# Sandwich-normed quantized-weight attention followed by a top-two mixture-of-experts feed-forward block

A Trainium2 kernel in Tile, and a series of changes to it. Each change is traced through the code, then its result is given.

The first half normalises `x` and splits it into high and low fp16 parts. It then runs 16 heads by 16 query tiles in one flat loop over `g`: scores go to PSUM, softmax runs on the scalar and vector engines, probabilities are transposed by DMA into `PT` tiles, and `pv_part` trails by `LAG = 6` iterations. Head outputs go to the DRAM tiles `ot_d`. The tail calls `out_proj` per block of 512 tokens for the output projection, two norms, the router and the transposed operands `xT` and `cT`. `ffn` then runs 11 chunks over all experts, with `out_proj(2)` and `out_proj(3)` called from inside `ffn(0)` and `ffn(1)` at `c == 4`. Tile supplies the semaphores and grants slots per tag, so data dependencies and slot releases order the engines.

## The inputs

The reference program's inputs, by name, type and shape:

~~~text
L0_attn_x: float32 [1, 2048, 256]
L0_attn_wq_codes: float32 [256, 2048]
L0_attn_wq_scales: float32 [8, 2048]
L0_attn_bq: float32 [2048]
L0_attn_wk_codes: float32 [256, 2048]
L0_attn_wk_scales: float32 [8, 2048]
L0_attn_bk: float32 [2048]
L0_attn_wv_codes: float32 [256, 2048]
L0_attn_wv_scales: float32 [8, 2048]
L0_attn_bv: float32 [2048]
L0_attn_wo_codes: float32 [2048, 256]
L0_attn_wo_scales: float32 [64, 256]
L0_attn_bo: float32 [256]
L0_ffn_Wr: float32 [256, 8]
L0_ffn_Wg: float32 [8, 256, 176]
L0_ffn_Wu: float32 [8, 256, 176]
L0_ffn_Wd: float32 [8, 176, 256]
~~~

## The kernel

This version passes the check below.

~~~python
from contextlib import ExitStack
import concourse.bass as bass
import concourse.tile as tile
from concourse import bass_isa, mybir
from concourse.masks import make_identity
from concourse._compat import with_exitstack
F32 = mybir.dt.float32
F32R = mybir.dt.float32r
BF = mybir.dt.bfloat16
HP = mybir.dt.float16
I32 = mybir.dt.int32
U32 = mybir.dt.uint32
AF = mybir.ActivationFunctionType
ALU = mybir.AluOpType
AX = mybir.AxisListType
PSUM = bass.MemoryType.PSUM
DRAM = bass.MemoryType.DRAM
S = 2048
D = 256
NH = 16
F = NH * 128
NT = S // 128
E = 8
I = 176
EI = E * I
NCH = EI // 128
EPS = 1e-5
ISQ = 1.0 / 128.0 ** 0.5
XS = 1024.0
PS = 16384.0
@with_exitstack
def sandwich(
    ctx: ExitStack,
    tc: tile.TileContext,
    x: bass.AP,
    wq_codes: bass.AP,
    wq_scales: bass.AP,
    bq: bass.AP,
    wk_codes: bass.AP,
    wk_scales: bass.AP,
    bk: bass.AP,
    wv_codes: bass.AP,
    wv_scales: bass.AP,
    bv: bass.AP,
    wo_codes: bass.AP,
    wo_scales: bass.AP,
    bo: bass.AP,
    wr: bass.AP,
    wg: bass.AP,
    wu: bass.AP,
    wd: bass.AP,
    sel: bass.AP,
    out: bass.AP,
):
    nc = tc.nc
    const = ctx.enter_context(tc.tile_pool(name="const", bufs=1))
    dram = ctx.enter_context(tc.tile_pool(name="dram", bufs=1, space=DRAM))
    ot_d = [dram.tile([128, NH, 2, 512], HP, name=f"ot_d{b}") for b in range(4)]
    nhalf = const.tile([128, 4], F32)
    nc.gpsimd.memset(nhalf, -0.5)
    bqT = const.tile([128, NH], F32)
    bkT = const.tile([128, NH], F32)
    sig = const.tile([128, 4], F32)
    def rstd_of(mv, n, pool):
        v = pool.tile([128, n], F32, name="ln_v")
        nc.vector.tensor_scalar(v, mv[:, :, 1], EPS, None, ALU.add)
        r = pool.tile([128, n], F32, name="ln_r")
        nc.gpsimd.tensor_tensor(r, v, nhalf[:, :n], ALU.pow)
        return r
    small = ctx.enter_context(tc.tile_pool(name="small", bufs=4))
    attn_ctx = ExitStack()
    xpool = attn_ctx.enter_context(tc.tile_pool(name="xT", bufs=1))
    xnT = xpool.tile([128, NT, 4, 128], HP)
    wpool = attn_ctx.enter_context(tc.tile_pool(name="w", bufs=2))
    stage = attn_ctx.enter_context(tc.tile_pool(name="stage", bufs=1))
    def load_w(g, which, stage):
        codes, scales = {
            "q": (wq_codes, wq_scales),
            "k": (wk_codes, wk_scales),
            "v": (wv_codes, wv_scales),
        }[which]
        cols = bass.ts(g, 512)
        sc = stage.tile([128, 2, 512], F32, name="st_s")
        sv = scales.rearrange("(kc b) n -> b kc n", b=4)
        for b in range(4):
            nc.gpsimd.dma_start(
                out=sc[32 * b : 32 * b + 32],
                in_=sv[b : b + 1, :, cols].to_broadcast([32, 2, 512]),
            )
        cd = stage.tile([128, 2, 512], F32, name="st_c")
        nc.gpsimd.dma_start(
            out=cd, in_=codes.rearrange("(kc p) n -> p kc n", p=128)[:, :, cols]
        )
        if which == "v":
            nc.gpsimd.tensor_scalar(sc, sc, sig[:, 1:2], 1.0, ALU.mult, ALU.mult)
        else:
            nc.gpsimd.tensor_scalar(sc, sc, 1.0 / XS, 1.0, ALU.mult, ALU.mult)
        w = wpool.tile([128, 2, 512], BF, name="w" + which)
        nc.gpsimd.tensor_tensor(w, cd, sc, ALU.mult)
        return w
    W = {}
    def get_w(g, pool):
        if g < NH // 4 and g not in W:
            W[g] = {w: load_w(g, w, pool) for w in ("k", "q", "v")}
    psS = attn_ctx.enter_context(tc.tile_pool(name="psS", bufs=3, space=PSUM))
    psA = attn_ctx.enter_context(tc.tile_pool(name="psA", bufs=1, space=PSUM))
    kqv = attn_ctx.enter_context(tc.tile_pool(name="kqv", bufs=2))
    soft = attn_ctx.enter_context(tc.tile_pool(name="soft", bufs=2))
    with tc.tile_pool(name="start", bufs=2) as st:
        smax = st.tile([128, 128], F32, bufs=1)
        nc.scalar.dma_start(
            out=smax, in_=wv_scales.rearrange("b (c n) -> (b c) n", n=128)
        )
        xv = x.rearrange("b (c t p) d -> p (b c) t d", p=128, t=4)
        xts = []
        for c in range(4):
            xt = st.tile([128, 4, D], F32, name="xt")
            nc.sync.dma_start(out=xt, in_=xv[:, c])
            xts.append(xt)
            if c == 0:
                nc.scalar.dma_start(out=bqT, in_=bq.rearrange("(h p) -> p h", p=128))
                nc.scalar.dma_start(out=bkT, in_=bk.rearrange("(h p) -> p h", p=128))
                sm = st.tile([128, 4], F32, bufs=1)
                nc.vector.tensor_reduce(sm[:, 0:1], smax, AX.X, ALU.max)
                nc.vector.tensor_scalar(sm[:, 1:2], sm[:, 0:1], 1e-30, None, ALU.max)
                nc.gpsimd.partition_all_reduce(
                    sm[:, 2:3], sm[:, 1:2], 128, bass_isa.ReduceOp.max
                )
                nc.vector.tensor_scalar(
                    sm.bitcast(I32)[:, 3:4],
                    sm.bitcast(I32)[:, 2:3],
                    0x7F800000,
                    None,
                    ALU.bitwise_and,
                )
                nc.vector.tensor_scalar(
                    sig[:, 2:3], sm[:, 3:4], 0.125, None, ALU.mult
                )
                nc.vector.reciprocal(sig[:, 0:1], sig[:, 2:3])
                nc.vector.tensor_scalar(
                    sig[:, 1:2], sig[:, 0:1], 1.0 / XS, None, ALU.mult
                )
            mv = st.tile([128, 4, 2], F32, name="mv")
            for t in range(4):
                bs = st.tile([128, 6], F32, name="bs", bufs=4)
                nc.vector.bn_stats(bs, xt[:, t, :])
                nc.vector.bn_aggr(mv[:, t, :], bs)
            r = rstd_of(mv, 4, st)
            r2 = st.tile([128, 4], F32, name="r2")
            nc.vector.tensor_scalar(r2, r, XS, None, ALU.mult)
            xn = st.tile([128, 4, D], F32, name="xn")
            for t in range(4):
                nc.vector.tensor_scalar(
                    xn[:, t, :], xt[:, t, :], mv[:, t, 0:1], r2[:, t : t + 1],
                    ALU.subtract, ALU.mult,
                )
            xhl = st.tile([128, 4, 2, D], HP, name="xhl")
            nc.scalar.copy(xhl[:, :, 0, :], xn)
            nc.vector.tensor_tensor(xhl[:, :, 1, :], xn, xhl[:, :, 0, :], ALU.subtract)
            nc.sync.dma_start_transpose(
                out=xnT[:, 4 * c : 4 * c + 4].rearrange("p t j q -> p (t j) q"),
                in_=xhl.rearrange("p t l d -> p (t l d)"),
            )
        get_w(0, st)
    pt = attn_ctx.enter_context(tc.tile_pool(name="pt", bufs=2))
    K = {}
    Q = {}
    V = {}
    def proj_qk(which, h, b):
        w = W[h // 4][which]
        bias = (bqT if which == "q" else bkT)[:, h : h + 1]
        ps = psA.tile([128, 512], F32, name="pj")
        col = bass.ts(h % 4, 128)
        n = 0
        for kc in range(2):
            for hl in range(2):
                nc.tensor.matmul(
                    ps, w[:, kc, col], xnT[:, 4 * b : 4 * b + 4, hl * 2 + kc, :],
                    start=(n == 0), stop=(n == 3),
                )
                n += 1
        t = kqv.tile([128, 2, 512], F32R, name=which + "T", bufs=8 if which == "k" else 2)
        nc.scalar.activation(t[:, 0, :], ps, AF.Identity, bias=bias)
        nc.vector.scalar_tensor_tensor(
            t[:, 1, :], ps, bias, t[:, 0, :].bitcast(F32), ALU.add, ALU.subtract
        )
        (Q if which == "q" else K)[(h, b)] = t
    def proj_v(p, t0, n):
        w = W[p // 2]["v"]
        col = bass.ts(p % 2, 256)
        ps = psA.tile([128, 512], F32, name="pj")
        for j in range(n):
            i = 0
            for kc in range(2):
                for hl in range(2):
                    nc.tensor.matmul(
                        ps[:, bass.ts(j, 256)], xnT[:, t0 + j, hl * 2 + kc, :],
                        w[:, kc, col], start=(i == 0), stop=(i == 3),
                    )
                    i += 1
        if t0 % 4 == 0:
            V[(p, t0 // 4)] = kqv.tile([128, 2, 4, 256], HP, name="v", bufs=7)
        v = V[(p, t0 // 4)]
        sl = slice(t0 % 4, t0 % 4 + n)
        psv = ps[:, : n * 256].rearrange("p (t d) -> p t d", d=256)
        nc.scalar.copy(v[:, 0, sl, :], psv)
        nc.vector.tensor_tensor(v[:, 1, sl, :], psv, v[:, 0, sl, :], ALU.subtract)
    PT = {}
    def scores_half(h, t, half, m):
        q = Q[(h, t // 4)]
        qc = bass.ts(t % 4, 128)
        s = psS.tile([128, 2, 512], F32, name="s")
        for j in range(2):
            k = K[(h, 2 * half + j)]
            nc.tensor.matmul(s[:, j, :], q[:, 0, qc], k[:, 0, :], start=True, stop=False)
            nc.tensor.matmul(s[:, j, :], q[:, 0, qc], k[:, 1, :], start=False, stop=False)
        for j in range(2):
            k = K[(h, 2 * half + j)]
            nc.tensor.matmul(s[:, j, :], q[:, 1, qc], k[:, 0, :], start=False, stop=True)
        nc.vector.tensor_reduce(
            m[:, half : half + 1], s.rearrange("p a b -> p (a b)"), AX.X, ALU.max
        )
        return s
    def negmax(m):
        nc.vector.tensor_scalar(
            m[:, 2:3], m[:, 0:1], m[:, 1:2], -ISQ, ALU.max, ALU.mult
        )
    def softmax(h, t, ss, m):
        p = soft.tile([128, S], F32, name="p")
        for half in range(2):
            nc.scalar.activation(
                p[:, bass.ts(half, 1024)], ss[half].rearrange("p a b -> p (a b)"),
                AF.Exp, bias=m[:, 2:3], scale=ISQ, accum_out=m[:, 3 + half : 4 + half],
            )
        return p
    def high_part(h, t, m, p):
        nc.vector.tensor_scalar(
            m[:, 5:6], m[:, 3:4], m[:, 4:5], 1.0 / PS, ALU.add, ALU.mult
        )
        nc.vector.reciprocal(m[:, 6:7], m[:, 5:6])
        hl = soft.tile([128, 2, S], HP, name="hl")
        nc.scalar.activation(hl[:, 0, :], p, AF.Copy, scale=m[:, 6:7])
        if t % 4 == 0:
            PT[(h, t // 4)] = pt.tile([128, 4, 32, 128], HP, name="pt")
        nc.sync.dma_start_transpose(
            out=PT[(h, t // 4)][:, t % 4, 0:16, :], in_=hl[:, 0, :]
        )
        return hl
    def low_part(h, t, m, p, hl, half):
        c = bass.ts(half, 1024)
        nc.vector.scalar_tensor_tensor(
            hl[:, 1, c], p[:, c], m[:, 6:7], hl[:, 0, c], ALU.mult, ALU.subtract
        )
        if half == 1:
            nc.sync.dma_start_transpose(
                out=PT[(h, t // 4)][:, t % 4, 16:32, :], in_=hl[:, 1, :]
            )
    pvps = {}
    def pv_part(h, b, c0, c1):
        d = PT[(h, b)]
        if c0 == 0:
            pvps[(h, b)] = psA.tile([128, 512], F32, name="pv")
        ps = pvps[(h, b)]
        dc = bass.ts(h % 2, 128)
        for c in range(c0, c1):
            v = V[(h // 2, c // 4)]
            vh, vl = v[:, 0, c % 4, dc], v[:, 1, c % 4, dc]
            nc.tensor.matmul(ps, vh, d[:, :, c, :], start=(c == 0), stop=False)
            nc.tensor.matmul(ps, vh, d[:, :, 16 + c, :], start=False, stop=False)
            nc.tensor.matmul(ps, vl, d[:, :, c, :], start=False, stop=(c == 15))
        if c1 == 16:
            o = soft.tile([128, 2, 512], HP, name="o")
            nc.scalar.activation(o[:, 0, :], ps, AF.Copy, scale=1.0 / PS)
            nc.vector.scalar_tensor_tensor(
                o[:, 1, :], ps, 1.0 / PS, o[:, 0, :], ALU.mult, ALU.subtract
            )
            nc.gpsimd.dma_start(out=ot_d[b][:, h], in_=o)
    proj_qk("q", 0, 0)
    for b in range(4):
        proj_qk("k", 0, b)
    for u in range(2):
        proj_v(0, 2 * u, 2)
    FILL = {0: ("q", 0, 1), 2: ("k", 1, 0), 4: ("q", 0, 2), 6: ("k", 1, 1),
            8: ("q", 0, 3), 10: ("k", 1, 2), 12: ("q", 1, 0), 14: ("k", 1, 3)}
    LAG = 6
    NS = NH * NT
    prev = None
    for g in range(NS + LAG + 4):
        h, t = divmod(g, NT)
        pvb, pvq = divmod(g - LAG, 4)
        pvh, pvb = divmod(pvb, 4)
        do_pv = 0 <= g - LAG < NS
        ss = []
        if g < NS:
            m = small.tile([128, 8], F32, name="m")
            for half in range(2):
                ss.append(scores_half(h, t, half, m))
        if do_pv:
            pv_part(pvh, pvb, 4 * pvq, 4 * pvq + 4)
        if g < NS:
            negmax(m)
        if prev is not None:
            low_part(*prev, 0)
        if g < NS:
            p = softmax(h, t, ss, m)
            if t in FILL:
                kind, dh, b = FILL[t]
                if h + dh < NH:
                    proj_qk(kind, h + dh, b)
            if h == 0 and t < 6:
                proj_v(0, 4 + 2 * t, 2)
            elif h % 2 == 0 and t in (3, 5, 7, 8) and h > 0:
                proj_v(h // 2, 12 + (3, 5, 7, 8).index(t), 1)
            elif h % 2 == 0 and t in (9, 11, 13, 15) and h + 2 < NH:
                proj_v(h // 2 + 1, (t - 9) // 2, 1)
            elif h % 2 == 1 and t % 2 == 1 and h + 1 < NH:
                proj_v((h + 1) // 2, 4 + t // 2, 1)
        cur = None
        if g < NS:
            cur = (h, t, m, p, high_part(h, t, m, p))
        if prev is not None:
            low_part(*prev, 1)
        prev = cur
        if g < NS:
            if t == 8 and h % 4 == 0:
                get_w(h // 4 + 1, stage)
    attn_ctx.close()
    tw = ctx.enter_context(tc.tile_pool(name="tw", bufs=1))
    ident = tw.tile([128, 128], F32)
    make_identity(nc, ident)
    ident_h = tw.tile([128, 128], HP)
    nc.vector.tensor_copy(ident_h, ident)
    iota8 = tw.tile([128, 8], F32)
    nc.gpsimd.iota(iota8, [[1, 8]], base=0, channel_multiplier=0,
                   allow_small_or_imprecise_dtypes=True)
    crow = tw.tile([128, D], F32)
    wo = tw.tile([128, NH, D], BF)
    gw = tw.tile([128, 2, 2, EI], F32R)
    uw = tw.tile([128, 2, 2, EI], F32R)
    dw = tw.tile([128, 2, NCH, D], F32R)
    rw = tw.tile([128, 2, 2, E], F32R)
    selt = tw.tile([16, EI], HP)
    x1 = tw.tile([128, NT, D], F32)
    nc.scalar.dma_start(out=selt, in_=sel)
    p_gu = ctx.enter_context(tc.tile_pool(name="p_gu", bufs=2, space=PSUM))
    p_c = ctx.enter_context(tc.tile_pool(name="p_c", bufs=1, space=PSUM))
    p_d = ctx.enter_context(tc.tile_pool(name="p_d", bufs=1, space=PSUM))
    p_t = ctx.enter_context(tc.tile_pool(name="p_t", bufs=1, space=PSUM))
    with tc.tile_pool(name="tw0", bufs=1) as t0:
        scb = t0.tile([128, NH, D], F32)
        cdo = t0.tile([128, NH, D], F32)
        so = wo_scales.rearrange("(h b) n -> b h n", b=4)
        for b in range(4):
            nc.scalar.dma_start(
                out=scb[32 * b : 32 * b + 32],
                in_=so[b : b + 1].to_broadcast([32, NH, D]),
            )
        nc.sync.dma_start(out=cdo, in_=wo_codes.rearrange("(h p) n -> p h n", p=128))
        for hh in range(4):
            sl = slice(4 * hh, 4 * hh + 4)
            nc.vector.tensor_tensor(wo[:, sl], cdo[:, sl], scb[:, sl], ALU.mult)
        bvT = t0.tile([128, NH], F32)
        nc.scalar.dma_start(out=bvT, in_=bv.rearrange("(h p) -> p h", p=128))
        bob = t0.tile([128, D], F32)
        nc.scalar.dma_start(out=bob, in_=bo.partition_broadcast(128))
        bv3 = t0.tile([128, NH, 3], BF)
        res = t0.tile([128, 2, NH], F32)
        nc.vector.tensor_copy(bv3[:, :, 0], bvT)
        nc.vector.tensor_tensor(res[:, 0], bvT, bv3[:, :, 0], ALU.subtract)
        nc.vector.tensor_copy(bv3[:, :, 1], res[:, 0])
        nc.vector.tensor_tensor(res[:, 1], res[:, 0], bv3[:, :, 1], ALU.subtract)
        nc.vector.tensor_copy(bv3[:, :, 2], res[:, 1])
        pb = p_t.tile([128, 512], F32, name="tp")
        for h in range(NH):
            nc.tensor.matmul(
                pb[:3, :D], bv3[:, h, :], wo[:, h, :], start=(h == 0), stop=(h == NH - 1)
            )
        b3 = t0.tile([3, D], F32)
        nc.vector.tensor_copy(b3, pb[:3, :D])
        one3 = t0.tile([3, 128], F32)
        nc.gpsimd.memset(one3, 1.0)
        pb2 = p_t.tile([128, 512], F32, name="tp")
        nc.tensor.matmul(pb2[:, :D], one3, b3, start=True, stop=True)
        nc.vector.tensor_tensor(crow, pb2[:, :D], bob, ALU.add)
    with tc.tile_pool(name="tw1", bufs=1) as t1:
        for src, dst in ((wg, gw), (wu, uw)):
            stg = t1.tile([128, 2, EI], F32, name="stg")
            for kc in range(2):
                nc.scalar.dma_start(
                    out=stg[:, kc].rearrange("p (e i) -> p e i", e=E),
                    in_=src.rearrange("e (kc p) i -> kc p e i", p=128)[kc],
                )
                nc.scalar.copy(dst[:, 0, kc], stg[:, kc])
                nc.vector.tensor_tensor(
                    dst[:, 1, kc], stg[:, kc], dst[:, 0, kc].bitcast(F32), ALU.subtract
                )
        stg = t1.tile([128, NCH, D], F32, name="stg")
        nc.scalar.dma_start(
            out=stg, in_=wd.rearrange("e i d -> (e i) d").rearrange("(c p) d -> p c d", p=128)
        )
        nc.scalar.copy(dw[:, 0], stg)
        nc.vector.tensor_tensor(dw[:, 1], stg, dw[:, 0].bitcast(F32), ALU.subtract)
        rst = t1.tile([128, 2, E], F32)
        nc.scalar.dma_start(out=rst, in_=wr.rearrange("(kc p) e -> p kc e", p=128))
        nc.vector.tensor_copy(rw[:, 0], rst)
        nc.vector.tensor_tensor(rw[:, 1], rst, rw[:, 0].bitcast(F32), ALU.subtract)
    tp = ctx.enter_context(tc.tile_pool(name="tp", bufs=2))
    hpool = ctx.enter_context(tc.tile_pool(name="hp", bufs=3))
    XT = {}
    CT = {}
    def out_proj(b):
        oin = []
        for j in range(4):
            oi = tp.tile([128, 4, 2, 512], HP, name="oi", bufs=4)
            nc.sync.dma_start(out=oi, in_=ot_d[b][:, 4 * j : 4 * j + 4])
            oin.append(oi)
        xt = tp.tile([128, 4, D], F32, name="xt")
        nc.sync.dma_start(
            out=xt, in_=x.rearrange("b (c t p) d -> p (b c) t d", p=128, t=4)[:, b]
        )
        at = tp.tile([128, 4, D], F32, name="at", bufs=1)
        mv = tp.tile([128, 4, 2], F32, name="mv")
        for t in range(4):
            ps = p_t.tile([128, 512], F32, name="tp")
            n = 0
            for h in range(NH):
                for hl in range(2):
                    nc.tensor.matmul(
                        ps[:, :D], oin[h // 4][:, h % 4, hl, bass.ts(t, 128)], wo[:, h, :],
                        start=(n == 0), stop=(n == 2 * NH - 1),
                    )
                    n += 1
            nc.vector.scalar_tensor_tensor(
                at[:, t, :], ps[:, :D], sig[:, 2:3], crow, ALU.mult, ALU.add
            )
            bs = tp.tile([128, 6], F32, name="bs", bufs=4)
            nc.vector.bn_stats(bs, at[:, t, :])
            nc.vector.bn_aggr(mv[:, t, :], bs)
        r = rstd_of(mv, 4, tp)
        mv2 = tp.tile([128, 4, 2], F32, name="mv2")
        for t in range(4):
            x1t = x1[:, 4 * b + t, :]
            nc.vector.tensor_scalar(
                at[:, t, :], at[:, t, :], mv[:, t, 0:1], r[:, t : t + 1],
                ALU.subtract, ALU.mult,
            )
            nc.vector.tensor_tensor(x1t, at[:, t, :], xt[:, t, :], ALU.add)
            bs = tp.tile([128, 6], F32, name="bs", bufs=4)
            nc.vector.bn_stats(bs, x1t)
            nc.vector.bn_aggr(mv2[:, t, :], bs)
        r2 = rstd_of(mv2, 4, tp)
        xn = tp.tile([128, 4, D], F32, name="xn2", bufs=1)
        xT = tp.tile([128, 2, 2, 512], F32R, name="xT")
        for t in range(4):
            nc.vector.tensor_scalar(
                xn[:, t, :], x1[:, 4 * b + t, :], mv2[:, t, 0:1], r2[:, t : t + 1],
                ALU.subtract, ALU.mult,
            )
        for kc in range(2):
            ps = p_t.tile([128, 512], F32, name="tp")
            for t in range(4):
                nc.tensor.transpose(ps[:, bass.ts(t, 128)], xn[:, t, bass.ts(kc, 128)], ident)
            nc.scalar.copy(xT[:, 0, kc], ps)
            nc.vector.tensor_tensor(
                xT[:, 1, kc], ps, xT[:, 0, kc].bitcast(F32), ALU.subtract
            )
        XT[b] = xT
        ps = p_t.tile([128, 512], F32, name="tp")
        for t in range(4):
            n = 0
            tc_ = bass.ts(t, 128)
            for kc in range(2):
                for a, w in ((0, 0), (0, 1), (1, 0)):
                    nc.tensor.matmul(
                        ps[:, 8 * t : 8 * t + 8], xT[:, a, kc, tc_], rw[:, w, kc, :],
                        start=(n == 0), stop=(n == 5),
                    )
                    n += 1
        lg = tp.tile([128, 4, 8], F32, name="lg")
        nc.vector.tensor_copy(lg, ps[:, :32].rearrange("p (t e) -> p t e", e=8))
        mx = tp.tile([128, 4, 8], F32, name="mx")
        ix = tp.tile([128, 4, 8], U32, name="ix")
        for t in range(4):
            nc.vector.max(mx[:, t, :], lg[:, t, :])
            nc.vector.max_index(ix[:, t, :], mx[:, t, :], lg[:, t, :])
        ixf = tp.tile([128, 4, 2], F32, name="ixf")
        nc.vector.tensor_copy(ixf, ix[:, :, 0:2])
        w12 = tp.tile([128, 4, 2], F32, name="w12")
        d12 = tp.tile([128, 4, 2], F32, name="d12")
        nc.vector.tensor_tensor(d12[:, :, 0], mx[:, :, 0], mx[:, :, 1], ALU.subtract)
        nc.vector.tensor_tensor(d12[:, :, 1], mx[:, :, 1], mx[:, :, 0], ALU.subtract)
        nc.scalar.activation(w12, d12, AF.Sigmoid)
        cw = tp.tile([128, 4, 2, 8], F32, name="cw")
        chl = tp.tile([128, 4, 16], HP, name="chl")
        for t in range(4):
            for j in range(2):
                nc.vector.tensor_scalar(
                    cw[:, t, j, :], iota8, ixf[:, t, j : j + 1], w12[:, t, j : j + 1],
                    ALU.is_equal, ALU.mult,
                )
        c32 = tp.tile([128, 4, 8], F32, name="c32")
        nc.vector.tensor_tensor(c32, cw[:, :, 0, :], cw[:, :, 1, :], ALU.add)
        nc.vector.tensor_scalar(c32, c32, 4096.0, None, ALU.mult)
        nc.vector.tensor_copy(chl[:, :, 0:8], c32)
        nc.vector.tensor_tensor(chl[:, :, 8:16], c32, chl[:, :, 0:8], ALU.subtract)
        pc = p_t.tile([16, 512], HP, name="tp")
        for t in range(4):
            nc.tensor.transpose(pc[:, bass.ts(t, 128)], chl[:, t, :], ident_h)
        cT = tp.tile([16, 512], HP, name="cT")
        nc.vector.tensor_copy(cT, pc)
        CT[b] = cT
    def ffn(b, mid):
        xT, cT = XT[b], CT[b]
        dps = p_d.tile([128, 4, D], F32, name="dps")
        hs = {}
        def down(c):
            hh = hs.pop(c)
            for t in range(4):
                tc_ = bass.ts(t, 128)
                nc.tensor.matmul(dps[:, t, :], hh[:, 0, tc_], dw[:, 0, c], start=(c == 0 and t % 2 == 0), stop=False)
                nc.tensor.matmul(dps[:, t, :], hh[:, 0, tc_], dw[:, 1, c], start=False, stop=False)
                nc.tensor.matmul(dps[:, t, :], hh[:, 1, tc_], dw[:, 0, c], start=False, stop=(c == NCH - 1 and t % 2 == 1))
        for c in range(NCH):
            cs = bass.ts(c, 128)
            pss = []
            for nm, w in (("g", gw), ("u", uw)):
                ps = p_gu.tile([128, 512], F32, name=nm)
                n = 0
                for kc in range(2):
                    for a, wl in ((0, 0), (1, 0), (0, 1)):
                        nc.tensor.matmul(
                            ps, w[:, wl, kc, cs], xT[:, a, kc, :],
                            start=(n == 0), stop=(n == 5),
                        )
                        n += 1
                pss.append(ps)
            pc = p_c.tile([128, 512], F32, name="c")
            nc.tensor.matmul(pc, selt[:, cs], cT, start=True, stop=True)
            sg = hpool.tile([128, 512], F32, name="sg")
            nc.scalar.activation(sg, pss[0], AF.Sigmoid)
            cu = hpool.tile([128, 512], F32, name="cu")
            nc.scalar.copy(cu, pc)
            nc.vector.tensor_tensor(sg, sg, pss[0], ALU.mult)
            nc.vector.tensor_tensor(cu, cu, pss[1], ALU.mult)
            nc.vector.tensor_tensor(sg, sg, cu, ALU.mult)
            hh = hpool.tile([128, 2, 512], F32R, name="hh")
            nc.scalar.copy(hh[:, 0], sg)
            nc.vector.tensor_tensor(hh[:, 1], sg, hh[:, 0].bitcast(F32), ALU.subtract)
            hs[c] = hh
            if c == 4 and mid is not None:
                mid()
            if c >= 2:
                down(c - 2)
        down(NCH - 2)
        down(NCH - 1)
        y = tp.tile([128, 4, D], F32, name="y")
        nc.scalar.copy(y, dps)
        mv = tp.tile([128, 4, 2], F32, name="mv")
        for t in range(4):
            bs = tp.tile([128, 6], F32, name="bs", bufs=4)
            nc.vector.bn_stats(bs, y[:, t, :])
            nc.vector.bn_aggr(mv[:, t, :], bs)
        r = rstd_of(mv, 4, tp)
        for t in range(4):
            nc.vector.tensor_scalar(
                y[:, t, :], y[:, t, :], mv[:, t, 0:1], r[:, t : t + 1],
                ALU.subtract, ALU.mult,
            )
        nc.vector.tensor_tensor(y, y, x1[:, 4 * b : 4 * b + 4, :], ALU.add)
        nc.sync.dma_start(
            out=out.rearrange("b (c t p) d -> p (b c) t d", p=128, t=4)[:, b], in_=y
        )
    out_proj(0)
    out_proj(1)
    for b in range(4):
        ffn(b, (lambda b=b: out_proj(b + 2)) if b < 2 else None)
_INS = [
    "L0_attn_x", "L0_attn_wq_codes", "L0_attn_wq_scales", "L0_attn_bq",
    "L0_attn_wk_codes", "L0_attn_wk_scales", "L0_attn_bk",
    "L0_attn_wv_codes", "L0_attn_wv_scales", "L0_attn_bv",
    "L0_attn_wo_codes", "L0_attn_wo_scales", "L0_attn_bo",
    "L0_ffn_Wr", "L0_ffn_Wg", "L0_ffn_Wu", "L0_ffn_Wd",
]
def kernel(**inputs):
    import numpy as np
    import concourse.bacc as bacc
    from concourse.bass_utils import run_bass_kernel_spmd
    nc = bacc.Bacc("TRN2", target_bir_lowering=False, num_devices=1)
    arrays, args = {}, []
    def add(name, a):
        a = np.ascontiguousarray(a)
        arrays[name] = a
        args.append(
            nc.dram_tensor(name, a.shape, mybir.dt.from_np(a.dtype), kind="ExternalInput").ap()
        )
    for name in _INS:
        add(f"in_{name}", inputs[name])
    sel = np.zeros((16, EI), np.float16)
    for e in range(E):
        sel[e, e * I : (e + 1) * I] = 2.0 ** -12
        sel[8 + e, e * I : (e + 1) * I] = 2.0 ** -12
    add("const_sel", sel)
    args.append(nc.dram_tensor("out_0", (1, S, D), F32, kind="ExternalOutput").ap())
    with tile.TileContext(nc) as tc:
        sandwich(tc, *args)
    r = run_bass_kernel_spmd(nc, [arrays], core_ids=[0])
    return r.results[0]["out_0"]
~~~

## The check

Each version is built for the chip and then run in the instruction-level simulator with its race detector on. The run must end, and the outputs must be finite and agree with the reference within bounds. A version can fail by a data race (a PSUM bank conflict among them), a semaphore race, a deadlock, NaN or inf, wrong values, a read of memory that it has not written, or a refusal by the build. The simulator fills memory that was never written with NaN and refuses most reads of bytes that still belong to an earlier tile. Tile gives a tile its slot at its first write; tiles of one tag take their slots in the order in which the code first writes them, while other ready work may be reordered; a deadlock over slots is found when the kernel is built.

## Change 1, to the kernel above

~~~diff
--- before.py
+++ after.py
@@ -450,7 +450,7 @@
             nc.vector.bn_aggr(mv2[:, t, :], bs)
         r2 = rstd_of(mv2, 4, tp)
         xn = tp.tile([128, 4, D], F32, name="xn2", bufs=1)
-        xT = tp.tile([128, 2, 2, 512], F32R, name="xT")
+        xT = tp.tile([128, 2, 2, 512], F32R, name="xT", bufs=3)
         for t in range(4):
             nc.vector.tensor_scalar(
                 xn[:, t, :], x1[:, 4 * b + t, :], mv2[:, t, 0:1], r2[:, t : t + 1],
@@ -506,7 +506,7 @@
         pc = p_t.tile([16, 512], HP, name="tp")
         for t in range(4):
             nc.tensor.transpose(pc[:, bass.ts(t, 128)], chl[:, t, :], ident_h)
-        cT = tp.tile([16, 512], HP, name="cT")
+        cT = tp.tile([16, 512], HP, name="cT", bufs=3)
         nc.vector.tensor_copy(cT, pc)
         CT[b] = cT
     def ffn(b, mid):
@@ -602,6 +602,7 @@
     add("const_sel", sel)
     args.append(nc.dram_tensor("out_0", (1, S, D), F32, kind="ExternalOutput").ap())
     with tile.TileContext(nc) as tc:
-        sandwich(tc, *args)
+        with tc.manual_schedule():
+            sandwich(tc, *args)
     r = run_bass_kernel_spmd(nc, [arrays], core_ids=[0])
     return r.results[0]["out_0"]
~~~

The change gives the `xT` and `cT` tags of `out_proj` three slots each and runs `sandwich` inside `tc.manual_schedule()`. Two things are to be checked: whether every tile's slot wait, such as that of `PT` in `high_part`, is met by instructions not queued behind it when order follows the code, and whether the tail's pools fit in SBUF with the added `xT` and `cT` slots.

`high_part` first writes `PT` tile k at g = 4k, so tile k+2 is first written by a sync-queue transpose at g = 4k+8. `pv_part` reads tile k at g = 4k+6 to 4k+9, so that transpose waits for tensor work one iteration later in the code. The matmuls at 4k+9 need tile k, complete after g = 4k+4, and `V`. The scores ahead of them need an `s` slot freed by the `Exp` of 4k+8, which precedes `high_part` on the scalar queue. The `hl` write before that `Exp`, at 4k+7, needs only transposes queued by 4k+6. Nothing returns to the waiting transpose, and every other tile's slot is freed by instructions earlier in the code. In the tail, `out_proj(2)` takes the third `xT` and `cT` slots, and `out_proj(3)` takes those `ffn(0)` has finished with.

Bytes per partition are 320 for `const` and `small`, 96,928 for `tw`, 87,360 for `tp` and 24,576 for `hp`. `tp` includes three `xT` of 8,192 and three `cT` of 1,024. The total is 209,184. The Trainium skill's SBUF page leaves about 208 KiB, 212,992 bytes, so the pools fit.

Verdict: it passes the check.

Result: the version passed the check.

## Change 2, on top of change 1

~~~diff
--- before.py
+++ after.py
@@ -506,7 +506,7 @@
         pc = p_t.tile([16, 512], HP, name="tp")
         for t in range(4):
             nc.tensor.transpose(pc[:, bass.ts(t, 128)], chl[:, t, :], ident_h)
-        cT = tp.tile([16, 512], HP, name="cT", bufs=3)
+        cT = tp.tile([16, 512], HP, name="cT")
         nc.vector.tensor_copy(cT, pc)
         CT[b] = cT
     def ffn(b, mid):
~~~

The change returns the `cT` tag to its pool's two slots, while `xT` keeps three and `tc.manual_schedule()` stays. Two things are to be checked: whether the `cT` write in the `out_proj(2)` that `ffn(0)` calls at `c == 4` waits on no read queued behind it, and whether each `selt` matmul in `ffn` reads the `cT` of its own block.

`out_proj(0)` and `out_proj(1)` fill both `cT` slots before `ffn(0)` starts. When `mid()` runs at `c == 4`, five of the eleven `selt` matmuls on block 0's tile have been queued and six come later; block 1's tile is read only in `ffn(1)`. So `nc.vector.tensor_copy(cT, pc)` of `out_proj(2)` stops the vector queue until trips 5 to 10 have read block 0's tile.

The tensor queue moves on. Trips 5 and 6 take the two `g` slots, freed by trips 3 and 4, and their `selt` matmuls run, since `nc.scalar.copy(cu, pc)` of trip 5 needs no vector result. Trip 7's `g` matmul then needs trip 5's slot, released by `nc.vector.tensor_tensor(sg, sg, pss[0], ALU.mult)`, which is queued behind the copy. The copy waits for the `selt` reads of trips 7 to 10, they stand behind trip 7's `g` matmul, that waits for the multiply, and the multiply waits for the copy.

`xT, cT = XT[b], CT[b]` binds each block's own tile at entry, so the second place holds; the circle alone stops the build.

Verdict: it deadlocks.

Result: the version deadlocked.

~~~text
DeadlockException: Deadlock detected!
Tile cT_14264 (needed by I-14265, InstTensorCopy from kernel.py::510) is waiting for a slot of tag 'cT' (without tag= or offset=, a tile's tag is its name) of pool 'tp' (bufs=2); all of that tag's slots are held by cT_13559, cT_13834.
Tile g_14354 (needed by I-14355, InstMatmult from kernel.py::531) is waiting for a slot of tag 'g' (without tag= or offset=, a tile's tag is its name) of pool 'p_gu' (bufs=2); all of that tag's slots are held by g_14278, g_14316.
If the tiles on a line above must be live at the same time, raise bufs= for their tag or give some of them another tag.
  line 604, in kernel: with tile.TileContext(nc) as tc:
~~~

## Change 3, on top of change 1

~~~diff
--- before.py
+++ after.py
@@ -450,7 +450,7 @@
             nc.vector.bn_aggr(mv2[:, t, :], bs)
         r2 = rstd_of(mv2, 4, tp)
         xn = tp.tile([128, 4, D], F32, name="xn2", bufs=1)
-        xT = tp.tile([128, 2, 2, 512], F32R, name="xT", bufs=3)
+        xT = tp.tile([128, 2, 2, 512], F32R, name="xT")
         for t in range(4):
             nc.vector.tensor_scalar(
                 xn[:, t, :], x1[:, 4 * b + t, :], mv2[:, t, 0:1], r2[:, t : t + 1],
~~~

The change returns the `xT` tag to its pool's two slots, while `cT` keeps three and `tc.manual_schedule()` stays. Two things are to be checked: whether every `gw` and `uw` matmul in `ffn` reads the `xT` of its own block, and whether the `xT` copies in an `out_proj` called through `mid()` can get a slot without waiting on matmuls that come after them.

`xT, cT = XT[b], CT[b]` runs once at the entry of `ffn`, and `out_proj(2)` later stores its tile under `XT[2]`. The `gw` and `uw` matmuls of `ffn(0)` therefore keep naming block 0's tile through all eleven trips, and the first place holds.

Both `xT` slots are filled by `out_proj(0)` and `out_proj(1)`. At `c == 4`, trips 0 to 4 of `ffn(0)` are queued; trips 5 to 10 still hold 72 matmuls that read block 0's `xT`, all behind `mid()` on the tensor queue. Block 1's tile waits for `ffn(1)`.

Inside `mid()`, the transposes for `kc` = 0 fill `ps`, the only `tp` slot of `p_t`. `nc.scalar.copy(xT[:, 0, kc], ps)` is the first write of the new `xT` and finds no slot. The tensor queue next reaches the `kc` = 1 transposes, which need the `tp` slot that is not free until this copy has run. So the copy waits for the 72 matmuls, they stand behind the transposes, and the transposes wait for the copy. With code order kept, no queue can step around it.

Verdict: it deadlocks.

Result: the version deadlocked.

~~~text
DeadlockException: Deadlock detected!
Tile tp_14193 (needed by I-14194, InstMatmult from kernel.py::462) is waiting for a slot of tag 'tp' (without tag= or offset=, a tile's tag is its name) of pool 'p_t' (bufs=1); all of that tag's slots are held by tp_14186.
Tile xT_14181 (needed by I-14191, InstTensorCopy from kernel.py::463) is waiting for a slot of tag 'xT' (without tag= or offset=, a tile's tag is its name) of pool 'tp' (bufs=2); all of that tag's slots are held by xT_13476, xT_13751.
If the tiles on a line above must be live at the same time, raise bufs= for their tag or give some of them another tag.
  line 604, in kernel: with tile.TileContext(nc) as tc:
~~~

## Change 4, on top of change 1

~~~diff
--- before.py
+++ after.py
@@ -602,7 +602,6 @@
     add("const_sel", sel)
     args.append(nc.dram_tensor("out_0", (1, S, D), F32, kind="ExternalOutput").ap())
     with tile.TileContext(nc) as tc:
-        with tc.manual_schedule():
-            sandwich(tc, *args)
+        sandwich(tc, *args)
     r = run_bass_kernel_spmd(nc, [arrays], core_ids=[0])
     return r.results[0]["out_0"]
~~~

The change removes `tc.manual_schedule()`, so Tile orders the instructions of `sandwich`, and leaves three slots each for `xT` and `cT`. Two things are to be checked: whether the `start` matmul of each `dps` bank in `down` stays ahead of the other matmuls into that bank, and whether the two `PT` slots are released and refilled without a cycle of waits.

`dps` is `[128, 4, D]` in fp32, 4,096 bytes per partition or two banks, with t = 0 and 1 in one and t = 2 and 3 in the other. `start=(c == 0 and t % 2 == 0)` is true once per bank. The Trainium skill's PSUM page says such a matmul clears the written-bits of the whole bank, and one without it overwrites where a bit is clear. So t = 1 must come after t = 0. The code issues t = 0 first, and Tile keeps any two accesses of one tensor that share a bank in the code's order, two matmuls by queue order only, so reordering cannot swap them. The next block's `dps` needs the single slot, held until `nc.scalar.copy(y, dps)`.

`PT` tile k+2 is first written at g = 4k+8, and tile k is last read at g = 4k+9. Those reads need tile k, complete after 4k+4, the `pv` bank held since 4k+6, and `V`, whose latest slice is projected at `t == 8` ahead of `high_part`. None needs tile k+2. The transpose without a slot is not ready while these matmuls can be, so they go ahead and free it.

Verdict: it passes the check.

Result: the version passed the check.

## Change 5, on top of change 4

~~~diff
--- before.py
+++ after.py
@@ -506,7 +506,7 @@
         pc = p_t.tile([16, 512], HP, name="tp")
         for t in range(4):
             nc.tensor.transpose(pc[:, bass.ts(t, 128)], chl[:, t, :], ident_h)
-        cT = tp.tile([16, 512], HP, name="cT", bufs=3)
+        cT = tp.tile([16, 512], HP, name="cT")
         nc.vector.tensor_copy(cT, pc)
         CT[b] = cT
     def ffn(b, mid):
~~~

The change returns the `cT` tag to its pool's two slots, with `xT` at three and Tile ordering the instructions. Two things are to be checked: whether the remaining `cT` reads of `ffn(0)` can be scheduled before the `cT` write of `out_proj(2)` that precedes them in the code, and whether the one-slot `tp` tag of `p_t`, held by `pc` until that write, blocks nothing those reads need.

The `cT` copy of `out_proj(2)` needs block 0's slot, and six `selt` matmuls of `ffn(0)`, trips 5 to 10, still read that tile. Each needs the one `c` slot, freed by `nc.scalar.copy(cu, pc)`. That copy needs one of three `cu` slots, freed by `nc.vector.tensor_tensor(sg, sg, cu, ALU.mult)`, whose inputs come from the `g`, `u` and `c` banks of its own trip. `hh` slots are freed by `down(c - 3)`. No link reads `CT[2]`, which is first used in `ffn(2)`. A copy without a slot is not ready, so Tile can place the vector work of trips 5 to 10 ahead of it; after trip 10's `selt` matmul the slot is free. `out_proj(3)` waits in the same manner on block 1's tile, whose remaining reads in `ffn(1)` need no other `cT` tile.

Meanwhile `pc` keeps the only `tp` slot of `p_t`. The trips draw PSUM from `p_gu`, `p_c` and `p_d` alone, and the tag's next user is the first `ps` of `out_proj(3)`, called inside `ffn(1)`. The held bank stops none of the six reads.

Verdict: it passes the check.

Result: the version passed the check.
